# A change to a kernel

A Trainium2 kernel in Tile. Each change is traced through the code before it is run; then its result is given, and at the end why.

## The inputs

The reference program's inputs, by name, type and shape:

~~~text
x: float32 [3327, 256]
adj: float32 [3327, 3327]
L0_gnn_W: float32 [256, 256]
L0_gnn_b: float32 [256]
L0_ffn_Wg: float32 [8, 256]
L0_ffn_bg: float32 [8]
L0_ffn_W1: float32 [8, 1024, 256]
L0_ffn_b1: float32 [8, 1024]
L0_ffn_W2: float32 [8, 256, 1024]
L0_ffn_b2: float32 [8, 256]
L1_gnn_W_proj: float32 [256, 256]
L1_gnn_b_proj: float32 [256]
L1_gnn_W_gcn: float32 [256, 256]
L1_gnn_b_gcn: float32 [256]
L1_ffn_router_w: float32 [8, 256]
L1_ffn_w1: float32 [8, 256, 256]
L1_ffn_b1: float32 [8, 256]
L1_ffn_w2: float32 [8, 256, 256]
L1_ffn_b2: float32 [8, 256]
~~~

## The kernel

This version passes the check below. Parts that the changes do not touch are left out, as marked.

~~~python
from contextlib import ExitStack, nullcontext
from types import SimpleNamespace
import concourse.bass as bass
import concourse.tile as tile
from concourse import mybir
from concourse._compat import with_exitstack
from concourse.bass import ds, ts
from concourse.masks import make_identity
F32 = mybir.dt.float32
BF16 = mybir.dt.bfloat16
I32 = mybir.dt.int32
AF = mybir.ActivationFunctionType
ALU = mybir.AluOpType
AX = mybir.AxisListType
PSUM = bass.MemoryType.PSUM
SP = mybir.EngineType.SP
PE = mybir.EngineType.PE
DVE = mybir.EngineType.DVE
N = 3327
P = 128
NT = 26
NP = NT * P
D = 256
DC = D // P
E = 8
H = 1024
PW = 256
NPAN = NP // PW
NCHUNK = 2
CJ = NT // NCHUNK
RING = 6
PIECE = CJ * PW
TOPK = 700
GROUP = 32
TINY = 1e-30
EPS = 1e-5
K = 2
SB = 256
SG = SB // P
AWAY = 4 * SB
PAIRS_MAX = K * NP // SB
SINGLES = E
WT, ID = D, D + 1
RW = D + 2
SPARE = K * NP
EARLY_PANS = 8, 9
EARLY = 8
LATE_PAIRS = PAIRS_MAX - EARLY
LATE = LATE_PAIRS + SINGLES
YROWS = SPARE + (LATE + E) * SB
FIXED = (4, 6)
def late_order(fixed, spread):
    gap = LATE_PAIRS // fixed if spread else LATE_PAIRS + 1
    order = []
    for q in range(LATE_PAIRS):
        order.append(q)
        if (q + 1) % gap == 0 and (q + 1) // gap <= fixed:
            order.append(LATE_PAIRS + (q + 1) // gap - 1)
    return order + [q for q in range(LATE_PAIRS, LATE) if q not in order]
BEHIND, LAST_BEHIND = 5, 11
BEGUN, FIRST_TILES, MORE_TILES = 12, 14, 22
WARM = 54
TIERS = 3
PLAN_ROOM = {
# ... lines 65 to 67 left out
HALF = CJ * P
PARTS = [(0, 4), (4, 3), (7, 3), (10, 3)]
SIDE = 2
UNITS = (
# ... lines 72 to 74 left out
BLK = {"wide": 2048, "xT": 512, "narrow": 512, "xT_arms": 512}
# ... lines 76 to 89 left out
def places_of(loads, ends, free):
    at = {}
    for i, q in enumerate(loads):
        at[q] = free[i] if i < RING else at[ends[i - RING]]
    return at, [at[q] for q in ends[len(loads) - RING :]]
LOADS, ENDS = zip(*(piece_orders(u, side) for u, side in zip(UNITS, (SIDE, 0))))
AT0, BLOCKS0 = places_of(LOADS[0], ENDS[0], list(range(RING)))
AT1, BLOCKS1 = places_of(LOADS[1], ENDS[1], [BLOCKS0[i] for i in (4, 5, 0, 1, 2, 3)])
FOURS = [(t, min(4, NT - t)) for t in range(0, NT, 4)]
# ... lines 99 to 123 left out
):
    nc = tc.nc
    const = ctx.enter_context(tc.tile_pool(name="const", bufs=1))
    state = ctx.enter_context(tc.tile_pool(name="state", bufs=1))
    work = ctx.enter_context(tc.tile_pool(name="work", bufs=3))
    dram = ctx.enter_context(tc.tile_pool(name="dram", bufs=1, space=bass.MemoryType.DRAM))
    psh = ctx.enter_context(tc.tile_pool(name="psh", bufs=2, space=PSUM))
    psy = ctx.enter_context(tc.tile_pool(name="psy", bufs=4, space=PSUM))
    pst = ctx.enter_context(tc.tile_pool(name="pst", bufs=2, space=PSUM))
    x = state.tile([P, NT, D], F32, name="x")
    s = state.tile([P, NT, D], F32, name="s")
    ring = [state.tile([P, PIECE], F32, name=f"ring{i}") for i in range(RING)]
    pad = state.tile([P, 4 * HALF], F32, name="pad")
    cum = state.tile([P, NT + 1, E], BF16, name="cum")
    piece_at = dict(AT0)
    def piece(pan, k):
        return ring[piece_at[pan, k]].rearrange("p (c w) -> p c w", w=PW)
# ... lines 141 to 147 left out
    def blk(name, n):
        at = blk_places[name][blk_at[name] % len(blk_places[name])]
        blk_at[name] += 1
        return pad[:, at : at + n]
    proj_sb = const.tile([P, DC, D], F32, name="proj_sb")
    gates = []
    def turn_gate(w):
        g = dram.tile([E, D], F32, name=f"gate{len(gates)}")
        with nc.allow_non_contiguous_dma("a few thousand elements"):
            d = nc.sync.dma_start(out=g.rearrange("e d -> d e"), in_=w)
        gates.append(g)
        return d
    def load_tokens(t, n):
        nc.sync.dma_start(out=x[:, t : t + n, :], in_=x_in[:, t : t + n, :])
    def load_slice(pan, t, n):
        nc.sync.dma_start(out=piece(pan, 0)[:, t : t + n, :], in_=adjT[pan, 0, :, t : t + n, :])
# ... lines 164 to 172 left out
    ones_sq = const.tile([P, P], BF16, name="ones_sq")
    nc.gpsimd.memset(ones_sq, 1.0)
    warm = psy.tile([P, P], F32, name="ps_warm", tag="py")
    for _ in range(WARM):
        nc.tensor.matmul(warm, lhsT=ones_sq, rhs=ones_sq, start=True, stop=True)
    ident = const.tile([P, P], F32, name="ident")
    make_identity(nc, ident)
    ones = const.tile([P, 1], F32, name="ones")
    nc.gpsimd.memset(ones, 1.0)
    before = const.tile([P, P], BF16, name="before")
# ... lines 183 to 192 left out
    lower = const.tile([P, E, E], F32, name="lower")
    nc.gpsimd.memset(lower, 0.0)
    upto = const.tile([P, E, E], F32, name="upto")
# ... lines 196 to 200 left out
    which = const.tile([P, K, E], F32, name="which")
    for k in range(K):
        nc.gpsimd.memset(which[:, k, :], float(k))
    count_i = work.tile([P, LATE_PAIRS], I32, name="wide_i", bufs=1)
    nc.gpsimd.iota(count_i, pattern=[[1, LATE_PAIRS]], base=0, channel_multiplier=0)
    blocks = const.tile([P, LATE_PAIRS], F32, name="blocks")
    nc.gpsimd.tensor_copy(blocks, count_i)
    def counting(name, n, step):
        f = const.tile([P, n], F32, name=name)
        nc.gpsimd.tensor_scalar(f, blocks[:, 0:n], float(step), None, ALU.mult)
        return f
# ... lines 212 to 215 left out
    ids_i = work.tile([P, NT, K], I32, name="wide_i", bufs=1)
    nc.gpsimd.iota(ids_i, pattern=[[K * P, NT], [1, K]], base=0, channel_multiplier=K)
    ids = const.tile([P, NT, K], F32, name="ids")
    nc.gpsimd.tensor_copy(ids, ids_i)
    spare_i = work.tile([P, LATE, SG], I32, name="wide_i", bufs=1)
    nc.gpsimd.iota(spare_i, pattern=[[SB, LATE], [P, SG]], base=SPARE, channel_multiplier=1)
    spare = const.tile([P, LATE, SG], F32, name="spare")
    nc.gpsimd.tensor_copy(spare, spare_i)
    slot_i = work.tile([P, SG], I32, name="wide_i", bufs=1)
    nc.gpsimd.iota(slot_i, pattern=[[P, SG]], base=-AWAY, channel_multiplier=1)
    slot = const.tile([P, SG], F32, name="slot")
    nc.gpsimd.tensor_copy(slot, slot_i)
    early_table = const.tile([P, 2, EARLY], I32, name="early_table")
    done = const.tile([P, E], F32, name="done")
    rows_written, early_rows, outputs, last_product, last_y = [], [], [], [], []
    after = mybir.DependencyInfo(mybir.DependencyClass.Sync, mybir.DependencyReason.DATA)
    def follow(later, earlier):
        for o in earlier:
            tc.add_manual_dep(later.ins, o.ins.name, after, reason="same rows of DRAM")
    def behind(instructions):
        if instructions and any(i is instructions[-1].ins for i in nc.cur_bb.bb.instructions):
            return tc.issue_after(instructions[-1].ins)
        return nullcontext()
    def by_feature(name, w, t=None):
        if t is None:
            t = const.tile([P, DC, w.shape[1]], F32, name=name)
        nc.gpsimd.dma_start(out=t, in_=w.rearrange("(c p) n -> p c n", p=P))
        return t
    def on_all_partitions(name, b):
        t = const.tile([P, b.shape[1]], F32, name=name)
        nc.gpsimd.dma_start(out=t, in_=b.partition_broadcast(P))
        return t
    def plain(name, a):
        t = const.tile(list(a.shape), F32, name=name)
        nc.gpsimd.dma_start(out=t, in_=a)
        return t
    gnn_b_sb = const.tile([P, D], F32, name="gnn_b_sb")
    f0_bg_sb = on_all_partitions("f0_bg_sb", f0_bg[0:1, :])
    gate = state.tile([P, E, D], F32, name="gate")
    def load_gate(g):
        nc.gpsimd.dma_start(
            out=gate.rearrange("p e d -> p (e d)"),
            in_=g.rearrange("e d -> (e d)").unsqueeze(0).partition_broadcast(P),
        )
    last_normalized, last_shift = [], []
    def statistics(t0, n, kept=None):
        mv, guess = kept or (
            work.tile([P, n, 2], F32, name="ln_mv"), work.tile([P, n], I32, name="ln_guess")
        )
        for g in range(n):
            st = work.tile([P, 6], F32, name="ln_st")
            nc.vector.bn_stats(out=st, in_=x[:, t0 + g, :])
            nc.vector.bn_aggr(out=mv[:, g, :], in_=st)
        ve = work.tile([P, n], F32, name="ln_ve")
        nc.vector.tensor_scalar(ve, mv[:, :, 1], EPS, None, ALU.add)
        nw = work.tile([P, n], F32, name="ln_nw")
# ... lines 272 to 275 left out
        for _ in range(3):
# ... lines 277 to 280 left out
    def shifted(mv, rs, n):
        shift = work.tile([P, n], F32, name="ln_shift")
        last_shift[:] = [nc.vector.scalar_tensor_tensor(
            shift, mv[:, :, 0], -1.0, rs, ALU.mult, ALU.mult
        )]
        return shift
    def scaled(out, t, g, rs, shift):
        nc.scalar.activation(
            out, x[:, t, :], AF.Identity, bias=shift[:, g : g + 1], scale=rs[:, g : g + 1]
        )
    def layernorm(t0, n, stats=None, at=0, xn=None):
        mv, rs = stats or statistics(t0, n)
        if xn is None:
            xn = work.tile([P, n, K, RW], F32, name="xn")
        for g in range(n):
            last_normalized[:] = [nc.vector.tensor_scalar(
                xn[:, g, 0, 0:D], x[:, t0 + g, :], mv[:, at + g, 0:1], rs[:, at + g : at + g + 1],
                ALU.subtract, ALU.mult,
            )]
        return xn
    def by_features(xn, n, name="xnT"):
        return turned_tiles([xn[:, g, 0, :] for g in range(n)], name)
    def turned_tiles(tiles, name):
        n = len(tiles)
        xnT = work.tile([P, DC, n * P], F32, name=name, bufs=2)
        pt = pst.tile([P, DC, n * P], F32, name="pt", tag="pt")
        for g in range(n):
            for c in range(DC):
                nc.tensor.transpose(pt[:, c, ts(g, P)], tiles[g][:, ts(c, P)], ident)
        nc.scalar.copy(xnT, pt)
        return xnT
    def node_features(i, lhsT, w_sb):
        ps = psy.tile([P, D], F32, name="ps_s", tag="py")
        for c in range(DC):
            nc.tensor.matmul(
                ps, lhsT=lhsT[:, c, :], rhs=w_sb[:, c, :], start=(c == 0), stop=(c == DC - 1)
            )
        nc.scalar.copy(s[:, i, :], ps)
    def add_relu(x_tile, ps, b_sb):
        t = work.tile([P, D], F32, name="gnn_t", bufs=2)
        nc.vector.tensor_tensor(t, ps, b_sb, ALU.add)
        nc.vector.scalar_tensor_tensor(x_tile, t, 0.0, x_tile, ALU.max, ALU.add)
    def filtered(a):
        nc.vector.scalar_tensor_tensor(a, a, 0.0, a, ALU.max, ALU.mult)
        nc.scalar.activation(a, a, AF.Tanh)
    last_piece, output_loads = [], []
    waiting_pieces = []
    def expect(loads):
        waiting_pieces[:] = loads
    def load_pieces(n, prepare=None, earlier=()):
        for _ in range(min(n, len(waiting_pieces))):
            pan, k = waiting_pieces.pop(0)
            a = piece(pan, k)
            with behind(earlier):
                d = nc.sync.dma_start(out=a, in_=adjT[pan, k])
            last_piece[:] = [d]
            if prepare:
                prepare(pan, k, a)
    def aggregate(b_sb, prepare, after):
        load_pieces(RING - 2 * NCHUNK, prepare)
        for pan in range(NPAN):
            chunks = [piece(pan, k) for k in range(NCHUNK)]
            ps = [psy.tile([P, D], F32, name="ps_g", tag="py") for _ in range(PW // P)]
            for k in range(NCHUNK):
                for it in range(PW // P):
                    for c in range(CJ):
                        j = k * CJ + c
                        nc.tensor.matmul(
                            ps[it],
                            lhsT=chunks[k][:, c, ts(it, P)],
                            rhs=s[:, j, :],
                            start=(j == 0),
                            stop=(j == NT - 1),
                        )
            for it in range(PW // P):
# ... lines 356 to 358 left out
    def half(k, h):
        return s[:, k * CJ : (k + 1) * CJ, ts(h, P)]
    def sum_features():
        b11, b12, b21, b22 = (half(k, h) for k in range(2) for h in range(2))
        t3, t2, t4, t1 = half_sums
        nc.vector.tensor_tensor(t1, b11, b12, ALU.subtract)
        nc.vector.scalar_tensor_tensor(t2, t1, -1.0, b22, ALU.mult, ALU.subtract)
        nc.vector.scalar_tensor_tensor(t4, t2, -1.0, b21, ALU.mult, ALU.subtract)
        nc.vector.tensor_tensor(t3, b22, b12, ALU.subtract)
    def product(ps, b, a, first=True, hooks=()):
        hooks = dict(hooks)
        for c in range(CJ):
            nc.tensor.matmul(
                ps, lhsT=b[:, c, :], rhs=a[:, c, :], start=(first and c == 0),
                stop=(c == CJ - 1), skip_group_check=not first,
            )
            if c in hooks:
                hooks[c]()
    def add_pieces(out, other):
        for lo, n in PARTS:
            part = slice(lo, lo + n)
            nc.vector.tensor_tensor(out[:, part, :], out[:, part, :], other[:, part, :], ALU.add)
    def aggregate_first(b_sb, w, w_sb, begin, count, route, listed, freed):
        sums, waiting, copied, counts = {}, [], [], []
        units = UNITS[0]
        def start(pan):
            sums[pan] = [psy.tile([P, PW], F32, name="ps_g", tag="py") for _ in range(DC)]
        def add(pan, j):
            for c in range(DC):
                nc.tensor.matmul(
                    sums[pan][c],
                    lhsT=s[:, j, ts(c, P)],
                    rhs=piece(pan, j // CJ)[:, j % CJ, :],
                    start=(j == 0),
                    stop=(j == NT - 1),
                )
        def weigh(pan, g, it):
            ps = psh.tile([P, D], F32, name="ps_o", tag="ph")
            for c in range(DC):
                nc.tensor.matmul(
                    ps, lhsT=g[:, c, ts(it, P)], rhs=w_sb[:, c, :], start=(c == 0),
                    stop=(c == DC - 1),
                )
            add_relu(x[:, pan * (PW // P) + it, :], ps, b_sb)
        def finish():
            if not waiting:
                return
            todo = list(waiting)
            waiting.clear()
            if todo[0][0] < NPAN - 1:
                listed()
            for pan, g in todo:
                for it in range(PW // P):
                    weigh(pan, g, it)
            if todo[0][0] == NPAN - 1:
                listed()
            for _ in route([pan for pan, _ in todo]):
                pass
        def finishing():
            todo = [(pan, g, it) for pan, g in waiting for it in range(PW // P)]
            pans = [pan for pan, _ in waiting]
            waiting.clear()
            hooks = {}
            for i, q in enumerate(todo):
                hooks[1 + i * 12 // len(todo)] = lambda q=q: weigh(*q)
            return hooks, pans
        def sums_of():
            return work.tile([P, DC, PW], F32, name="xnT", bufs=2)
        def copy(out, ps):
            copied.append(nc.scalar.copy(out, ps))
        def count_next():
            if counts:
                count(*counts.pop(0), copied)
        def loads(n):
            for _ in range(n):
                counts.extend(waiting_pieces[:1])
                load_pieces(1)
        def free(pan, k):
            if waiting_pieces:
                loads(1)
            else:
                freed(pan, k)
        def rest(pan, first, hooks=(), behind_=BEHIND):
            hooks = dict(hooks)
            for j in range(first, NT):
                add(pan, j)
                if j == first + behind_:
                    finish()
                if j in hooks:
                    hooks[j]()
            g = sums_of()
            for c in range(DC):
                copy(g[:, c, :], sums[pan][c])
            waiting.append((pan, g))
        def pair(p1, p2, ps_x, ps_q, ps_b, ps_z):
            a11, a12, a21, a22 = (piece(pan, k) for pan in (p1, p2) for k in range(NCHUNK))
            b11, b21, b22 = half(0, 0), half(1, 0), half(1, 1)
            t3, t2, t4, t1 = half_sums
            hooks, pans = finishing()
            product(ps_x, b11, a11, hooks=hooks)
            g1, g2 = sums_of(), sums_of()
            copy(g1[:, 0, :], ps_x)
# ... lines 461 to 465 left out
            copy(g2[:, 0, :], ps_q)
            routing = route(pans)
            next(routing)
            add_pieces(a22, a11)
            count_next()
            product(ps_b, b21, a12)
            nc.vector.tensor_tensor(g1[:, 0, :], g1[:, 0, :], ps_b, ALU.add)
            add_pieces(a12, a22)
            next(routing)
            product(ps_z, t1, a21)
            copy(g2[:, 1, :], ps_z)
# ... lines 477 to 488 left out
            )
            for _ in routing:
                pass
            free(p1, 0)
            waiting.extend([(p1, g1), (p2, g2)])
# ... lines 494 to 497 left out
        with tc.issue_after(last_piece[0].ins):
            turn_gate(f0_wgT)
        loads(2)
        with tc.issue_after(last_piece[0].ins):
            turn_gate(f1_rT)
        for pan in range(SIDE):
            start(pan)
        for j in range(0, CJ, 2):
            for pan in range(SIDE):
                for i in range(j, min(j + 2, CJ)):
                    add(pan, i)
        for _ in range(SIDE):
            count_next()
        for pan in range(SIDE):
            free(pan, 0)
        for pan in range(SIDE):
# ... lines 514 to 516 left out
            count_next()
            rest(pan, CJ)
            free(pan, 1)
        for _ in range(NCHUNK * SIDE):
            count_next()
        banks = [psy.tile([P, PW], F32, name="ps_g", tag="py") for _ in range(4)]
        for u in units[SIDE:-1]:
            begin(u[0])
            pair(*u, *banks)
            banks.append(banks.pop(0))
        sums[NPAN - 1] = banks[0:2]
        for _ in range(NCHUNK):
            count_next()
        rest(NPAN - 1, 0, {CJ: layer0.turn_first}, LAST_BEHIND)
        return finish
    def rows_of(a, t0, n):
        return a[t0 * P : (t0 + n) * P, :].rearrange("(n p) d -> p n d", p=P)
    def scores(xns, n, all_n=None):
        sc = work.tile([P, all_n or n, E], F32, name="rt_sc", bufs=2)
        for g in range(n):
            xn = xns[g // 2][:, g % 2, 0, 0:D]
            for e in range(E):
                product = work.tile([P, D], F32, name="rt_product", bufs=1)
                nc.vector.scalar_tensor_tensor(
                    product, xn, 1.0, gate[:, e, :], ALU.mult, ALU.mult,
                    accum_out=sc[:, g, e : e + 1],
                )
        return sc
    def scores_by_product(xnT, n, w_sb, sc=None):
        pg = pst.tile([P, n, E], F32, name="pg", tag="pt")
        for g in range(n):
            for c in range(DC):
                nc.tensor.matmul(
                    pg[:, g, :],
                    lhsT=xnT[:, c, ts(g, P)],
                    rhs=w_sb[:, c, :],
                    start=(c == 0),
                    stop=(c == DC - 1),
                )
        if sc is None:
            sc = work.tile([P, n, E], F32, name="rt_sc", bufs=2)
        nc.vector.tensor_copy(sc, pg)
        return sc
    def top_two(sc, n):
        mine = sc.unsqueeze(3).to_broadcast([P, n, E, E])
        others = sc.unsqueeze(2).to_broadcast([P, n, E, E])
        gt = work.tile([P, n, E, E], F32, name="rt_gt", bufs=1)
        eq = work.tile([P, n, E, E], F32, name="rt_eq", bufs=1)
# ... lines 565 to 570 left out
        rank = work.tile([P, n, E], F32, name="rt_rank", bufs=2)
        nc.vector.tensor_reduce(rank, gt, AX.X, ALU.add)
        both = work.tile([P, n, E], BF16, name="rt_both", bufs=2)
        nc.vector.tensor_scalar(both, rank, float(K), None, ALU.is_lt)
        sel = work.tile([P, n, K, E], F32, name="rt_sel", bufs=2)
# ... lines 576 to 580 left out
        )
        return sel, chosen(sel, sc, n), both
    def chosen(sel, values, n):
        m = work.tile([P, n, K, E], F32, name="rt_m", bufs=2)
        nc.vector.tensor_tensor(
            m, sel, values.unsqueeze(2).to_broadcast([P, n, K, E]), ALU.mult
        )
        v = work.tile([P, n, K], F32, name="rt_v", bufs=2)
        nc.vector.tensor_reduce(v, m, AX.X, ALU.add)
        return v
    def weights(sc, n, bias=None, now=False):
        if bias is not None:
            nc.vector.tensor_tensor(sc, sc, bias.unsqueeze(1).to_broadcast([P, n, E]), ALU.add)
        sel, top, both = top_two(sc, n)
        d = work.tile([P, n], F32, name="rt_d", bufs=2)
        nc.vector.tensor_tensor(d, top[:, :, 1], top[:, :, 0], ALU.subtract)
        if now:
            nc.scalar.activation(d, d, AF.Exp)
            return sel, both, shares(d, n)
        return sel, both, d
    def shares(d, n):
        w = work.tile([P, n, K], F32, name="rt_w", bufs=2)
        nc.vector.tensor_scalar(w[:, :, 0], d, 1.0, None, ALU.add)
        nc.vector.reciprocal(w[:, :, 0], w[:, :, 0])
        nc.vector.tensor_tensor(w[:, :, 1], w[:, :, 0], d, ALU.mult)
        return w
    def normalized(t, n, on_scalar=False):
        stats = statistics(t, n)
        if not on_scalar:
            return [layernorm(t + at, 2, stats, at) for at in range(0, n, 2)]
        shift = shifted(*stats, n)
        xns = [work.tile([P, 2, K, RW], F32, name="xn") for _ in range(0, n, 2)]
        for g in range(n):
            scaled(xns[g // 2][:, g % 2, 0, 0:D], t + g, g, stats[1], shift)
        return xns
    routed = []
    def list_waiting():
        while routed:
            list_tokens(*routed.pop(0))
    def list_tokens(xns, sel, both, w, t0, n, xlist, group):
        if group == "0":
            nc.scalar.activation(w, w, AF.Exp)
        for i, xn in enumerate(xns):
            at = 2 * i
            nc.gpsimd.tensor_copy(xn[:, :, 1, 0:D], xn[:, :, 0, 0:D])
            nc.gpsimd.tensor_copy(xn[:, :, :, ID], ids[:, t0 + at : t0 + at + 2, :])
        pr = pst.tile([P, n, E], F32, name="pr", tag="pt")
# ... lines 628 to 632 left out
        if group == "0":
            w = shares(w, n)
        for i, xn in enumerate(xns):
            nc.gpsimd.tensor_copy(xn[:, :, :, WT], w[:, 2 * i : 2 * i + 2, :])
        row = work.tile([P, n, E], F32, name="rt_row", bufs=2)
# ... lines 638 to 640 left out
        idx = work.tile([P, n * K], I32, name="rt_idx", bufs=2)
        nc.vector.tensor_copy(idx, chosen(sel, row, n).rearrange("p n k -> p (n k)"))
        for g in range(n):
            for k in range(K):
                q = g * K + k
                row_ = xns[g // 2][:, g % 2, k, :]
                d = scatter(xlist, idx[:, q : q + 1], row_, "rows" + group)
                tc.declare_no_dep(d.ins, group="early" + group, reason="not rows of full blocks")
                rows_written.append(d)
    def scatter(a, index, rows_, group):
        d = nc.gpsimd.indirect_dma_start(
            out=a[:, :],
            out_offset=bass.IndirectOffsetOnAxis(ap=index, axis=0),
            in_=rows_,
            in_offset=None,
        )
        tc.declare_no_dep(d.ins, group=group, reason="all have rows of their own")
        tc.add_to_no_dep_group(group, d.ins)
        return d
    def tokens(routed, name="pl_cnt"):
        pc = pst.tile([P, E], F32, name="pc", tag="pt")
        nc.tensor.matmul(pc, lhsT=ones_sq, rhs=cum[:, routed, :], start=True, stop=True)
        cnt = work.tile([P, E], F32, name=name, bufs=1)
        nc.vector.tensor_copy(cnt, pc)
        return cnt
    room = []
    def temporary(name, *dims):
        if not room:
            t = work.tile([P, *dims], F32, name=name, bufs=1)
            return t
        free, places = room
        n = 1
        for d in dims:
            n *= d
        at = places.setdefault(name, sum(PLAN_ROOM[q] for q in places))
        assert n <= PLAN_ROOM[name]
        t = free[:, at : at + n]
        return t.rearrange("p (a b) -> p a b", b=dims[1]) if len(dims) == 2 else t
    def parts_of(cnt, less, name):
        nr = rows.shape[1]
        lim = work.tile([P, E], F32, name="pl_lim", bufs=1)
        nc.vector.tensor_scalar(lim, cnt, float(-less), None, ALU.add)
        more = work.tile([P, E, nr], F32, name="pl_more", bufs=1)
# ... lines 684 to 689 left out
        nb = work.tile([P, E], F32, name=name, bufs=1)
        nc.vector.tensor_reduce(nb, more, AX.X, ALU.add)
        return nb
    def by_tier(a):
        return a.rearrange("p (r e) -> p r e", e=E)
    def steps(nb, n):
        nv = nb.shape[1]
        tiers = nv // E
        ee = work.tile([P, tiers, E, E], F32, name="pl_ee", bufs=1)
# ... lines 699 to 705 left out
        end = work.tile([P, nv], F32, name="pl_end", bufs=1)
# ... lines 707 to 719 left out
    def in_tiers(nb, base, tiers):
        nbt = work.tile([P, tiers * E], F32, name="pl_nbt", bufs=1)
        baset = work.tile([P, tiers * E], F32, name="pl_baset", bufs=1)
# ... lines 723 to 738 left out
    def ids_and_leads(v, nb, base, size):
        nv = nb.shape[1]
        nc.vector.memset(v, 1.0)
        for r in range(E, nv, E):
            nc.vector.memset(v[:, 0, r - 1 : r], float(1 - E))
        lead = v[:, 1, 0 : nv - 1]
        nc.vector.scalar_tensor_tensor(
            lead, nb[:, 0 : nv - 1], float(size), base[:, 0 : nv - 1], ALU.mult, ALU.add
        )
        nc.vector.tensor_tensor(lead, lead, base[:, 1:nv], ALU.subtract)
    def taken(out, nb, end, room):
        nc.vector.tensor_tensor(out, nb, end, ALU.subtract)
        nc.vector.tensor_scalar(out, out, float(room), 0.0, ALU.add, ALU.max)
        nc.vector.tensor_tensor(out, out, nb, ALU.min)
    def sums_before(past, v, n, m):
        nv = v.shape[2]
        sums = work.tile([P, m, n], F32, name="pl_sums", bufs=1)
        for q in range(m):
            tmp = temporary("pl_tmp", n, nv)
            nc.vector.tensor_tensor(
                tmp, past, v[:, q, :].unsqueeze(1).to_broadcast([P, n, nv]), ALU.mult
            )
            nc.vector.tensor_reduce(sums[:, q, :], tmp, AX.X, ALU.add)
        return sums
    def plan_early(pans):
# ... lines 764 to 767 left out
        v = work.tile([P, 3, 2 * E], F32, name="pl_v", bufs=1)
        ids_and_leads(v, nb2, base2, SB)
        sums = sums_before(past, v, EARLY, 2)
        row = work.tile([P, EARLY], F32, name="pl_row", bufs=1)
# ... lines 772 to 776 left out
        took2 = work.tile([P, 2 * E], F32, name="pl_took2", bufs=1)
        taken(took2, nb2, end, EARLY)
        nc.vector.tensor_tensor(done, took2[:, 0:E], took2[:, E:], ALU.add)
    def plan(place=None):
# ... lines 781 to 795 left out
        took3 = work.tile([P, TIERS * E], F32, name="pl_took3", bufs=1)
        taken(took3, nbt, end, LATE_PAIRS)
        took = work.tile([P, E], F32, name="pl_took", bufs=1)
# ... lines 799 to 801 left out
        base = work.tile([P, E], F32, name="pl_base", bufs=1)
# ... lines 803 to 807 left out
        singles_f = work.tile([P, 1], F32, name="pl_singles_f", bufs=1)
# ... lines 809 to 811 left out
    def usual(covered, small, tier=None):
        most = work.tile([P, 1], F32, name="pl_most", bufs=1)
        ok = work.tile([P, 1], F32, name="pl_ok", bufs=1)
        for i, (tiles, rows_) in enumerate(covered):
# ... lines 816 to 829 left out
        flag = work.tile([P, 1], I32, name="pl_flag", bufs=1)
        nc.vector.tensor_copy(flag, ok)
        return nc.values_load(flag[0:1, 0:1], min_val=0, max_val=1)
    def places(cnt, nb, base, size, starts_, n, at, table, own, aside):
        nv = nb.shape[1]
        end, past = steps(nb, n)
        last = work.tile([P, nv], F32, name="pl_last", bufs=1)
# ... lines 837 to 844 left out
        v = work.tile([P, 3, nv], F32, name="pl_v", bufs=1)
# ... lines 846 to 850 left out
        row = work.tile([P, n], F32, name="pl_row", bufs=1)
# ... lines 852 to 854 left out
        first = work.tile([P, n], F32, name="pl_first", bufs=1)
# ... lines 856 to 862 left out
        used = work.tile([P, n], F32, name="pl_used", bufs=1)
# ... lines 864 to 878 left out
    def experts(xlist, ys, group, fixed, n_hidden, func, w1T, b1, w2T, b2, copy, order_of_places, kept=None,
# ... lines 880 to 897 left out
        def expert(t, late, engines):
            table, col = late[0] if t >= EARLY else early_table, col_of(t)
            if known and t >= EARLY:
                if col < known[0]:
                    return col % E
                if known[1] and engines != [SP]:
                    return known[1][col - known[0]]
            return nc.values_load(table[0:1, 0, col : col + 1], engines=engines, min_val=0, max_val=E - 1)
        def know(n):
            known[:] = [n, None]
        def know_rest(late):
            _, known[1] = nc.values_load_multi_w_load_instructions(
                late[0][0:1, 0, known[0] : LATE_PAIRS + fixed], engines=[PE, DVE], min_val=0,
                max_val=E - 1,
            )
        def col_of(t):
            return t if t < EARLY else order[t - EARLY]
        def groups_of(t):
            return SG if t < EARLY or order[t - EARLY] < LATE_PAIRS else 1
        def load(late):
            with behind([b[0] for b in loaded[-1:]]):
                load_one(late)
# ... lines 920 to 924 left out
            def view(name):
                q, at, n = where[name]
                return ring[order_of_places[(base + q) % RING]][:, at : at + n]
# ... lines 928 to 962 left out
        def turned(xb, n, place=None):
            pt = psh.tile([P, DC, n * P], F32, name="ptb", tag="ph")
            for g in range(n):
                for c in range(DC):
                    nc.tensor.transpose(pt[:, c, ts(g, P)], xb[:, g, ts(c, P)], ident)
            xT = blk("xT", DC * SB) if place is None else place
            xT = xT.rearrange("p (c b) -> p c b", c=DC)
            xT = xT[:, :, 0 : n * P]
            copy(xT, pt)
            return xT
        def halves(a, k, i):
            return a[:, k * hc_n // 2 : (k + 1) * hc_n // 2, ts(i, P)]
        def prepare(t):
# ... lines 976 to 988 left out
            tokens_ = [
                work.tile([P, DC, 2 * P], F32, name=name, bufs=2).rearrange(
# ... lines 991 to 995 left out
        def weighed_bias(t):
            xb, bb2 = loaded[t][1], loaded[t][5]
            y = blk("narrow", SG * D).rearrange("p (g d) -> p g d", d=D)
            with behind(last_hidden):
                for g in range(SG):
                    nc.scalar.activation(y[:, g, :], bb2, AF.Copy, scale=xb[:, g, WT : WT + 1])
            return y
        def difference(sums, hT):
            a11, a21 = halves(hT, 0, 0), halves(hT, 0, 1)
            nc.vector.tensor_tensor(sums[1][2], a11, a21, ALU.subtract)
        def first(xT, w1, bb1, n, sums=None):
            hT = blk("narrow" if kept else "wide", hc_n * SB)
            hT = hT.rearrange("p (c b) -> p c b", b=SB)[:, :, 0 : n * P]
            for hc in range(hc_n):
                ps = psh.tile([P, n * P], F32, name="ps_h", tag="ph")
# ... lines 1011 to 1024 left out
        def place_of(t, late):
            xb, col, n = loaded[t][1], col_of(t), groups_of(t)
            index = work.tile([P, SG], I32, name="index", bufs=6)[:, 0:n]
            with behind(last_y):
                if t < EARLY:
                    nc.vector.tensor_copy(index, xb[:, :, ID])
                else:
                    _, own, aside = late[0:3]
                    index_f = index.bitcast(F32)
                    nc.vector.tensor_tensor(index_f, xb[:, :, ID], own[:, col, 0:n], ALU.mult)
                    nc.vector.tensor_tensor(index, index_f, aside[:, col, 0:n], ALU.add)
            return index
        def put(y, index, g):
            d = scatter(ys, index[:, g : g + 1], y[:, g, :], "outputs" + group)
            tc.declare_no_dep(d.ins, group="read" + group, reason="not rows read by then")
            outputs.append(d)
        def second_seven(t, late, hT, sums, y):
# ... lines 1042 to 1049 left out
            ps_x, ps_q, ps_b, ps_z = (
                psy.tile([P, P], F32, name="ps_y", tag="py") for _ in range(4)
            )
            def multiply(ps, a, b, first=True):
                for c in range(hc_n // 2):
                    last_product[:] = [nc.tensor.matmul(
                        ps, lhsT=a[:, c, :], rhs=b[:, c, :], start=(first and c == 0),
                        stop=(c == hc_n // 2 - 1), skip_group_check=not first,
                    )]
            def put_in(g, half_, ps):
                part = y[:, g, ts(half_, P)]
                last_y[:] = [nc.vector.scalar_tensor_tensor(
                    part, ps, xb[:, g, WT : WT + 1], part, ALU.mult, ALU.add
                )]
# ... lines 1064 to 1080 left out
        def second(t, late, hT):
# ... lines 1082 to 1090 left out
            else:
                if not several:
                    wide = blk("wide", H // P * SB)
                    for at in range(0, H // P * SB, SG * D):
                        y = wide[:, at : at + SG * D]
                        several.append(y.rearrange("p (g d) -> p g d", d=D))
                y = several.pop(0)
            for g in range(n):
                ps = psy.tile([P, D], F32, name="ps_y", tag="py")
# ... lines 1100 to 1112 left out
        ready = {}
        def turn_first():
            ready[0] = turned(loaded[0][1], groups_of(0))
        always = EARLY + LATE_PAIRS + fixed
        ahead = {}
        def prepare_next():
            t = len(started)
            ahead[t] = prepare(t)
        def step(late, end=always, place=None, between=None):
            t = len(started)
            started.append(t)
            while len(loaded) < min(t + RING // places, end):
                load(late)
            if t not in ready:
# ... lines 1127 to 1132 left out
            if between:
                with behind(last_hidden):
                    between()
            if t + 1 < min(len(loaded), end):
                ready[t + 1] = turned(loaded[t + 1][1], groups_of(t + 1), place)
            if sums:
# ... lines 1139 to 1141 left out
        def steps_to(late, stop):
            while len(started) < stop:
                step(late, max(stop, always))
        def rest(late):
            steps_to(late, always)
            n_singles = nc.values_load(late[3][0:1, 0:1], min_val=0, max_val=SINGLES)
            with tc.If(n_singles > fixed):
                steps_to(late, total)
        def tiers_done():
            return EARLY + order.index(E - 1) + 1
        def state():
            several.clear()
            return list(started), list(loaded), dict(ready), list(outputs)
        def back_to(old):
            several.clear()
            started[:], loaded[:], outputs[:] = old[0], old[1], old[3]
            known.clear()
            ready.clear()
            ready.update(old[2])
        return SimpleNamespace(
            load=load, step=step, rest=rest, loaded=loaded, steps_to=steps_to, started=started,
            state=state, back_to=back_to, know=know, know_rest=know_rest,
            turn_first=turn_first, prepare_next=prepare_next, tiers_done=tiers_done(), always=always,
        )
    def load_outputs(yt, ys, t0, n, written, group=None):
        d = nc.sync.dma_start(
            out=yt,
            in_=ys[t0 * P * K : (t0 + n) * P * K, :].rearrange(
                "(n p k) d -> p n (k d)", p=P, k=K
            ),
        )
        follow(d, written)
        if group:
            tc.add_to_no_dep_group(group, d.ins)
        output_loads.append(d)
    def add_loaded(yt, t0, n):
        x_t = x[:, t0 : t0 + n, :]
        for k in range(K):
            nc.vector.tensor_tensor(x_t, x_t, yt[:, :, k * D : (k + 1) * D], ALU.add)
    def add_outputs(yt, ys, t0, n):
        load_outputs(yt, ys, t0, n, outputs)
        add_loaded(yt, t0, n)
    xlist0 = dram.tile([E * NP, RW], F32, name="xlist0")
    xlist1 = dram.tile([E * NP, RW], F32, name="xlist1")
    ys0 = dram.tile([YROWS, D], F32, name="ys0")
    ys1 = dram.tile([YROWS, D], F32, name="ys1")
    positive = const.tile([P, NPAN, PW // GROUP, NCHUNK], F32, name="positive")
    below = const.tile([P, 1], F32, name="below")
    nc.gpsimd.memset(below, -TINY)
    nc.gpsimd.memset(cum[:, 0, :], 0.0)
    def fill(*lists):
        with tc.issue_after(last_piece[0].ins):
            room_ = work.tile([P, DC, 2 * P], F32, name="h2T", bufs=2).rearrange("p c n -> p (c n)")
# ... lines 1195 to 1217 left out
            layernorm(t0, n0, xn=s[:, t0 : t0 + n0, :].unsqueeze(2))
            continue
        with behind(last_shift):
            mv, rs = statistics(t0, n0)
            shift = shifted(mv, rs, n0)
        for g in range(n0):
            scaled(s[:, t0 + g, :], t0 + g, g, rs, shift)
    g1_wg_sb = const.tile([P, DC, D], F32, name="g1_wg_sb")
    f1_r_sb = const.tile([P, DC, E], F32, name="f1_r_sb")
    f1_b1_sb = const.tile(list(f1_b1.shape), F32, name="f1_b1_sb")
    g1_bp_sb = const.tile(list(g1_bp.shape), F32, name="g1_bp_sb")
    for t, w in [
        (gnn_b_sb, g0_b[0:1, :].partition_broadcast(P)),
        (g1_wg_sb, g1_wg.rearrange("(c p) n -> p c n", p=P)),
        (f1_r_sb, f1_rT.rearrange("(c p) n -> p c n", p=P)),
        (f1_b1_sb, f1_b1),
        (g1_bp_sb, g1_bp),
    ]:
        follow(nc.gpsimd.dma_start(out=t, in_=w), last_normalized)
    def count(pan, k, copied):
        for i in range(PW // GROUP):
            sign = work.tile([P, CJ, GROUP], BF16, name="sign", bufs=1)
            with behind(copied):
                nc.scalar.activation(
                    sign, piece(pan, k)[:, :, ts(i, GROUP)], AF.Sign, bias=below,
                    accum_out=positive[:, pan, i, k : k + 1],
                )
    layer0 = experts(
        xlist0, ys0, "0", FIXED[0], H, AF.Relu, f0_w1T, f0_b1, f0_w2T, f0_b2,
        nc.scalar.copy, BLOCKS0, seven=range(3, EARLY + LATE_PAIRS + FIXED[0] - 1),
    )
    def tiles_of(pans):
        return pans[0] * (PW // P), len(pans) * (PW // P)
    def route0(pans):
        if pans[0] == 0:
            load_gate(gates[0])
        t, n = tiles_of(pans)
        xns = normalized(t, n, on_scalar=n == 4)
        yield
        sc = scores(xns, n)
        yield
        routed.append((xns, *weights(sc, n, f0_bg_sb), t, n, xlist0, "0"))
    def listed0():
        if not routed or len(routed) == 1 and routed[0][4] == 0:
            return
        last = routed[-1][4] + routed[-1][5]
        list_waiting()
        if last == EARLY_PANS[0] * (PW // P):
            plan_early(EARLY_PANS[0])
    freed = []
    def freed0(pan, k):
        freed.append((pan, k))
        if len(freed) % NCHUNK == 0:
            layer0.load(None)
    def begin(pan):
        if pan in (1, 8):
            fill(xlist0 if pan == 1 else xlist1)
    finish_last = aggregate_first(gnn_b_sb, g0_w, proj_sb, begin, count, route0, listed0, freed0)
    layer0.step(None, between=finish_last)
    layer0.step(None)
    with tc.issue_after(last_product[0].ins):
        list_waiting()
    by_feature(None, g1_wp, proj_sb)
    nc.gpsimd.dma_start(out=gnn_b_sb, in_=g1_bg[0:1, :].partition_broadcast(P))
    ng = NPAN * PW // GROUP
    pc = pst.tile([1, ng * NCHUNK], F32, name="pcr", tag="pt")
    nc.tensor.matmul(
        pc, lhsT=ones, rhs=positive.rearrange("p n i k -> p (n i k)"), start=True, stop=True
    )
    sums = const.tile([1, ng], F32, name="most_sums")
    nc.vector.tensor_reduce(sums, pc.rearrange("o (n k) -> o n k", k=NCHUNK), AX.X, ALU.add)
    most_all = const.tile([1, 1], F32, name="most_all")
# ... lines 1290 to 1293 left out
    most_int = const.tile([1, 1], I32, name="most_int")
    nc.vector.tensor_copy(most_int, most_all)
    late = plan(positive.rearrange("p n i k -> p (n i k)"))
    layer0.steps_to(late, layer0.tiers_done)
    written = list(outputs)
    layer0.steps_to(late, layer0.always - 5)
    in_s = s.rearrange("p n d -> p (n d)")
    at = BEGUN * K * D
    layer0.step(late, place=in_s[:, at : at + DC * SB])
    first_usual = usual(
        [(BEGUN, late[4][:, E : 2 * E])],
        [(late[5][0:1, :], FIXED[0]), (most_all, TOPK + 0.5)],
    )
    before_branch, rows_before = layer0.state(), list(rows_written)
    begun_stats = (
        const.tile([P, BEGUN, 2], F32, name="begun_mv"), const.tile([P, BEGUN], I32, name="begun_rs")
    )
    begun = []
    for t, n in FOURS:
        if t < BEGUN:
            yt = in_s[:, t * K * D : (t + n) * K * D]
            begun.append((yt.rearrange("p (n d) -> p n d", n=n), t, n))
    def add_begun():
        for b in begun:
            add_loaded(*b)
# ... lines 1319 to 1322 left out
    def turned_pairs():
        for i, (t0, n0) in enumerate(FOURS):
            yt = ring[outputs_at[i % NCHUNK]][:, 0 : n0 * K * D]
            yt = yt.rearrange("p (n d) -> p n d", n=n0)
            with behind(normal):
# ... lines 1328 to 1332 left out
                for at in range(0, n0, 2):
                    xn = layernorm(t0 + at, 2, stats, t0 + at if t0 < BEGUN else at)
                    xnT = by_features(xn, 2)
                    if at + 2 == n0:
                        normal.append(last_normalized[0])
                    yield t0 + at, xnT
    def second_features(t, xnT):
        n = 2
        h2T = work.tile([P, DC, n * P], F32, name="h2T", bufs=2)
        for oc in range(DC):
            ps = psh.tile([P, n * P], F32, name="ps_p", tag="ph")
            for c in range(DC):
                nc.tensor.matmul(
                    ps,
                    lhsT=proj_sb[:, c, ts(oc, P)],
                    rhs=xnT[:, c, :],
                    start=(c == 0),
                    stop=(c == DC - 1),
                )
            h2 = nc.scalar.activation(h2T[:, oc, :], ps, AF.Tanh, bias=g1_bp_sb[:, oc : oc + 1])
        second.append(h2)
        for g in range(n):
            node_features(t + g, h2T[:, :, ts(g, P)], g1_wg_sb)
    def between():
        load_gate(gates[1])
# ... lines 1358 to 1360 left out
        for pair in turned_pairs():
            waiting.append(pair)
            if len(waiting) > 1:
                second_features(*waiting.pop(0))
        second_features(*waiting.pop(0))
# ... lines 1366 to 1370 left out
        for pan in range(ahead):
            n_loads = len(begun) + (NCHUNK if pan == 0 else 0)
            load_pieces(NCHUNK, filter_behind, output_loads[0:n_loads])
    def filter_chunk(pan, k, a):
        with behind(normal if pan == ahead else ()):
            nc.vector.tensor_scalar(a, a, 0.0, None, ALU.max)
        nc.scalar.activation(a, a, AF.Square)
        nc.scalar.activation(a, a, AF.Tanh)
    def filter_behind(pan, k, a):
        first = pan == 0 and k == 0
        with tc.issue_after(normal[-2 if first else -1].ins):
            nc.vector.tensor_scalar(a, a, 0.0, None, ALU.max)
        with tc.issue_after(second[-3 if first else -2].ins):
            for q in range(4):
                part = a.rearrange("p c w -> p (c w)")[:, ts(q, PIECE // 4)]
                nc.scalar.activation(part, part, AF.Square)
                nc.scalar.activation(part, part, AF.Tanh)
    w2_all = in_s[:, 0 : E * DC * D].rearrange("p (e c d) -> p e c d", e=E, c=DC)
    def new_layer1():
        return experts(
            xlist1, ys1, "1", FIXED[1], D, AF.Gelu, f1_w1, f1_b1, f1_w2, f1_b2,
            nc.scalar.copy, BLOCKS1, kept=(EARLY // 2, w2_all, gate, f1_b1_sb),
        )
    def after1(layer1, pan):
        t, n = tiles_of([pan])
        list_waiting()
        xns = normalized(t, n)
        sc = scores(xns, n) if pan < NPAN - 1 else scores_by_product(by_features(xns[0], n), n, f1_r_sb)
        routed.append((xns, *weights(sc, n, now=True), t, n, xlist1, "1"))
        x_t = x[:, t : t + n, :]
        nc.gpsimd.tensor_tensor(x_t, x_t, xns[0][:, :, 0, 0:D], ALU.add)
        if pan == EARLY_PANS[1]:
            plan_early(EARLY_PANS[1])
        if NPAN - 3 <= pan < NPAN - 1:
            for _ in range(NCHUNK):
                layer1.load(None)
    def panels1(layer1, turn=False):
        def after(pan):
            if pan < NPAN - 1:
                after1(layer1, pan)
                if turn and pan == NPAN - 2:
                    layer1.turn_first()
            else:
                list_waiting()
        return after
# ... lines 1416 to 1429 left out
    def finish(groups):
        for i, (t, n) in enumerate(groups):
            yt = ring[i % RING][:, 0 : n * K * D].rearrange("p (n d) -> p n d", n=n)
            add_outputs(yt, ys1, t, n)
            nc.scalar.dma_start(out=rows_of(out, t, n), in_=x[:, t : t + n, :])
    with tc.If(first_usual > 0) as arms:
# ... lines 1436 to 1460 left out
        with tc.If(second_usual > 0) as inner:
            layer1.know(2 * E)
            waiting, asked, added, k = [], [], [], 0
            def store_added(until):
                while added and added[0][1] <= until:
                    t, n = added.pop(0)[0]
                    nc.scalar.dma_start(out=rows_of(out, t, n), in_=x[:, t : t + n, :])
            while len(layer1.started) < layer1.always:
# ... lines 1469 to 1478 left out
                if waiting and at > waiting[0][1] + (1 if k < FIRST_TILES // 2 else 2):
                    tiles, _, written = waiting.pop(0)
                    yt = ring[k % RING][:, PIECE - 2 * K * D :].rearrange("p (n d) -> p n d", n=2)
                    load_outputs(yt, ys1, *tiles, written, "read1")
                    asked.append((yt, tiles, at))
                    k += 1
                if at in (EARLY + E, EARLY + 2 * E):
                    tiles = range(0, FIRST_TILES, 2) if at == EARLY + E else range(FIRST_TILES, MORE_TILES, 2)
                    waiting.extend(((t, 2), at, list(outputs)) for t in tiles)
            assert not waiting
            store_added(at)
# ... lines 1490 to 1503 left out
    with arms.Else():
# ... lines 1505 to 1515 left out
        with tc.If(most_reg > TOPK) as many:
            with tc.tile_pool(name="topk", bufs=1) as tk:
# ... lines 1518 to 1529 left out
def topk_rows(tc, pool, places, psy, pst, adj, s, x, b_sb, ident, filtered, add_relu):
# ... lines 1531 to 1535 left out
    with tc.For_i(0, NT, 1) as i:
        nc.sync.dma_start(out=f, in_=adj[ts(i, P), :])
        filtered(f)
        thr = pool.tile([P, 1], I32, name="thr")
        nc.vector.memset(thr, 0)
        cand = pool.tile([P, 1], I32, name="cand")
        cnt = pool.tile([P, 1], F32, name="cnt_k")
        enough = pool.tile([P, 1], I32, name="enough")
# ... lines 1544 to 1553 left out
        room = pool.tile([P, 1], F32, name="room")
# ... lines 1555 to 1557 left out
        lim = pool.tile([P, 1], F32, name="lim")
        nc.vector.memset(lim, 0.0)
        cand_l = pool.tile([P, 1], F32, name="cand_l")
        fits = pool.tile([P, 1], F32, name="fits")
# ... lines 1562 to 1574 left out
        for j in range(0, NT, 2):
            pt = pst.tile([P, 2, P], F32, name="ptk", tag="pt")
# ... lines 1577 to 1579 left out
        ps = psy.tile([P, D], F32, name="ps_k", tag="py")
# ... lines 1581 to 1605 left out
):
# ... lines 1607 to 1609 left out
    def columns(b, n):
        b = np.asarray(b)
        return np.moveaxis(b.reshape(*b.shape[:-1], n, P), -1, 0)
# ... lines 1613 to 1640 left out
    for name, a in arrays.items():
        a = np.ascontiguousarray(a)
        feeds[f"in_{name}"] = a
        args.append(
            nc.dram_tensor(
# ... lines 1646 to 1648 left out
    args.append(nc.dram_tensor("out_x", (NP, D), F32, kind="ExternalOutput").ap())
# ... lines 1650 to 1654 left out
~~~

## The check

Each version is built for the chip and then run in the instruction-level simulator with its race detector on. The run must end, and the outputs must be finite and agree with the reference within bounds. A version can fail by a data race, a semaphore race, a deadlock, NaN or inf, wrong values, a read of memory that it has not written, or a refusal by the build. The simulator fills memory that was never written with NaN and refuses most reads of bytes that still belong to an earlier tile. Tile gives a tile its slot at its first write; tiles of one tag take their slots in the order in which the code first writes them, while other ready work may be reordered; a deadlock over slots is found when the kernel is built. The race detector takes semaphore waits and drains, with what follows from them, as order. Queue order serves between TensorE's matmuls and transposes, except in the row-tile case below; on another engine it does not order a compute instruction's write after an earlier compute instruction's read, whatever the distance. It also counts as data races, when nothing orders them, two engines on one PSUM bank and 32-partition quadrant, reads included; two matmuls from different row tiles of one tiling mode into one bank and quadrant; and two Pool instructions in which different Q7 cores both read or both write the same 16 partitions, the cores being counted from each operand's start partition. A wait on an engine's compute instruction covers its earlier compute instructions. Most reads of SBUF or PSUM bytes last written under another tensor's name are refused, padding included.

## Change 1, to the kernel above

~~~diff
--- before.py
+++ after.py
@@ -412,7 +412,18 @@
                     weigh(pan, g, it)
             if todo[0][0] == NPAN - 1:
                 listed()
-            for _ in route([pan for pan, _ in todo]):
+            routing = route([pan for pan, _ in todo])
+            if len(todo) == 1:
+                for _ in routing:
+                    pass
+            else:
+                next(routing)
+                last_pair.append(routing)
+        last_pair = []
+        def turn_last_pair():
+            next(last_pair[0])
+        def score_last_pair():
+            for _ in last_pair[0]:
                 pass
         def finishing():
             todo = [(pan, g, it) for pan, g in waiting for it in range(PW // P)]
@@ -527,13 +538,14 @@
         sums[NPAN - 1] = banks[0:2]
         for _ in range(NCHUNK):
             count_next()
-        rest(NPAN - 1, 0, {CJ: layer0.turn_first}, LAST_BEHIND)
+        hooks = {CJ: layer0.turn_first, CJ + 7: turn_last_pair, NT - 1: score_last_pair}
+        rest(NPAN - 1, 0, hooks, LAST_BEHIND)
         return finish
     def rows_of(a, t0, n):
         return a[t0 * P : (t0 + n) * P, :].rearrange("(n p) d -> p n d", p=P)
-    def scores(xns, n, all_n=None):
-        sc = work.tile([P, all_n or n, E], F32, name="rt_sc", bufs=2)
-        for g in range(n):
+    def scores(xns, n, tiles=None):
+        sc = work.tile([P, n, E], F32, name="rt_sc", bufs=2)
+        for g in tiles or range(n):
             xn = xns[g // 2][:, g % 2, 0, 0:D]
             for e in range(E):
                 product = work.tile([P, D], F32, name="rt_product", bufs=1)
@@ -1224,12 +1236,14 @@
             scaled(s[:, t0 + g, :], t0 + g, g, rs, shift)
     g1_wg_sb = const.tile([P, DC, D], F32, name="g1_wg_sb")
     f1_r_sb = const.tile([P, DC, E], F32, name="f1_r_sb")
+    f0_wg_sb = const.tile([P, DC, E], F32, name="f0_wg_sb")
     f1_b1_sb = const.tile(list(f1_b1.shape), F32, name="f1_b1_sb")
     g1_bp_sb = const.tile(list(g1_bp.shape), F32, name="g1_bp_sb")
     for t, w in [
         (gnn_b_sb, g0_b[0:1, :].partition_broadcast(P)),
         (g1_wg_sb, g1_wg.rearrange("(c p) n -> p c n", p=P)),
         (f1_r_sb, f1_rT.rearrange("(c p) n -> p c n", p=P)),
+        (f0_wg_sb, f0_wgT.rearrange("(c p) n -> p c n", p=P)),
         (f1_b1_sb, f1_b1),
         (g1_bp_sb, g1_bp),
     ]:
@@ -1254,7 +1268,13 @@
         t, n = tiles_of(pans)
         xns = normalized(t, n, on_scalar=n == 4)
         yield
-        sc = scores(xns, n)
+        if pans[-1] == NPAN - 2:
+            xnT = by_features(xns[0], 2, "h2T")
+            yield
+            sc = scores([None] + xns[1:], n, range(2, n))
+            scores_by_product(xnT, 2, f0_wg_sb, sc[:, 0:2, :])
+        else:
+            sc = scores(xns, n)
         yield
         routed.append((xns, *weights(sc, n, f0_bg_sb), t, n, xlist0, "0"))
     def listed0():
~~~

### Trace

1. The diff, hunk by hunk.
 - `finish()`: for one waiting panel the `routing` generator is drained. For two it is advanced once and kept in `last_pair`. `turn_last_pair` and `score_last_pair` are added.
 - `rest(NPAN - 1, ...)`: hooks at j = 13, 20 and 25 instead of 13 alone.
 - `scores`: `all_n` gives way to `tiles`; it touches tags `rt_sc` and `rt_product`.
 - New const `f0_wg_sb` [128, 2, 8] F32, with one more Pool-queue DMA in the load loop.
 - `route0`: for `pans[-1] == 11`, tiles 0 and 1 go through `by_features` (tag `h2T`, PSUM tag `pt`) and `scores_by_product` (PSUM tag `pt`). Tiles 2 and 3 stay on VectorE.

2. Which calls of `finish` see one or two panels? NPAN = 3328 / 256 = 13 and SIDE = 2. `rest(0, 13)` calls it at j = 18 with `waiting` empty, so it returns. `rest(1, 13)` calls it with `[(0, g)]`, length 1, and drains. Panel 1 is taken by `finishing()` in the first pair. Each `pair` leaves two panels for the next `finishing()`. The last pair leaves two for `rest(12, 0)`, where j = 0 + 11 calls `finish` with length 2. `tiles_of` requires consecutive panels, and panels 2 to 11 make five pairs, so the kept generator is for [10, 11]. The call through `finish_last` sees `[(12, g)]`, length 1. `last_pair` is thus filled exactly once, before hook 20. The name is bound when `aggregate_first` runs past its assignment, before any call of `finish`.

3. Do the generator advances line up? For [10, 11], `next(routing)` at j = 11 runs `normalized` and stops at the first `yield`. Hook 20 runs `by_features` and stops at the yield inside the `if`. Hook 25 computes the scores, passes the outer yield and reaches `routed.append`. The loop `range(first, NT)` includes 25. In `pair`, the two `next(routing)` calls and the final loop serve generators with `pans[-1]` of at most 9, which have two yields as before. No StopIteration can arise.

4. Is the pair listed at the right time? At j = 11, `listed()` runs before `route`, since `todo[0][0]` is 10; it lists panels 8 and 9. For panel 12, `todo[0][0] == NPAN - 1` calls `listed()` after `weigh` and before `route([12])`. By then hook 25 has appended the [10, 11] entry. Its `last` is 24, so `plan_early` (16) is not triggered again. The late append is therefore still in time.

5. `xn` slots: three. The pair [10, 11] first writes two at j = 11, after the list of [8, 9] was traced. Panel 12 first writes one, after `listed()` has traced the scatters that free the pair's tiles. That order is what it was, and the new readers (transposes, scores) come before those scatters. No slot waits on an instruction behind it.

6. Indices in `scores([None] + xns[1:], n, range(2, n))`: n = 4 and `tiles` is range(2, 4), which is truthy. `xns[g // 2]` for g = 2 and 3 is element 1, the real second tile; `None` is never indexed. `sc` is [128, 4, 8]; rows 2 and 3 are written by `accum_out`. `scores_by_product(..., sc[:, 0:2, :])` takes the given view and `nc.vector.tensor_copy(sc, pg)` writes [128, 2, 8] from [128, 2, 8]. All four rows are written before `weights` adds `f0_bg_sb`. The other printed callers pass only `(xns, n)`, so losing `all_n` breaks none of them.

7. Are the transposes legal? `tiles[g][:, ts(c, P)]` reads columns 0..255 of a 258-wide row. Those columns were written by `scaled(xns[g // 2][:, g % 2, 0, 0:D], ...)`, and WT and ID are outside the reads. `pt` is 2 × 256 fp32, which is 2048 bytes, one bank. All operands start at partition 0 with 128 rows, so there is a single row tile.

8. Does the new PE work disturb the open accumulation of panel 12? `sums[12]` lies in two `psy` banks. `pt` and `pg` are `pst` tiles, in banks of their own. The Trainium skill's PSUM page says that a first matmul clears written-bits only in its own bank and the quadrants it writes. In `pg`, g = 0 closes at c = 1 before g = 1 starts. The clear by g = 1 touches bits of a finished group, not its data.

9. Could tag `pt` (2 slots) deadlock? First writes in order are the `pr` tile of the list at j = 11, `pt` at j = 20, `pg` at j = 25, then `pr` for [10, 11]. `pt` is released by `nc.scalar.copy(xnT, pt)` and `pg` by the VectorE copy, and neither needs later PE work. The transposes at j = 20 need `scaled`, which needs statistics and `add_relu`, which need the `weigh` matmuls traced at j = 11. The chain points backwards on every engine. Part of `list_tokens` is left out; its printed `pr` allocation is unchanged.

10. Tag `h2T`, 2 slots of 2048 bytes: the new tile has the shape `[P, DC, 256]` already used there. Earlier holders are the `room_` tiles of `fill`, traced at panels 1 and 8, whose readers precede this copy. Parts of `fill` and `prepare` are left out. The printed `prepare` calls belong to steps, after this `rest`, and the new tile's last reader is the `pg` matmul at j = 25. Using `h2T` also keeps the two `xnT` slots for the panel sums: `g` of 12 needs one after `weigh` has read those of 10 and 11.

11. Who writes `f0_wg_sb`, and is it the right matrix? The Pool-queue DMA writes the whole tile from `f0_wgT.rearrange("(c p) n -> p c n", p=P)`. `turn_gate(f0_wgT)` already treats that input as [D, E], and `gate` carries the same numbers, so `rhs=w_sb[:, c, :]` pairs feature c·128 + p with its row. The DMA is traced long before hook 25, and the matmul waits on it through the tile. `follow(..., last_normalized)` ties it only to input normalization, already traced. Input DRAM is only read.

12. Are the values equal enough? Both ways are 256-term fp32 dot products of the same rows with the same weights; they differ only at rounding level. A top-two change needs a near-tie at rounding level among 256 tokens. Small risk, no certain error.

13. Space: 2 × 8 × 4 = 64 bytes per partition more. The total cannot be formed, because several tiles are left out; growth is small.

14. Neighbours: the scores moved later on VectorE still precede `weights` and the list. ScalarE's `xnT` copy at j = 20 precedes the copies of panel 12's sums, and its PSUM source is in another bank. `layer0.turn_first` stays at 13 with `psh` banks. Every new buffer is a Tile tile, so the waits are generated.

15. Weighing: no fault was found. The riskiest new access is the partial fill of `sc` from two sources, closed by `range(2, n)` together with `sc[:, 0:2, :]`. Next is the split generator, closed by hook `NT - 1` running before the `listed()` for panel 12. What remains is the unseen space margin and near-ties in routing. The forecast is a pass.

Verdict before the run: it passes the check (chance of passing: 87 in 100).

### Result

The version passed the check. It also gave the right result on a Trainium2 chip.

## Why change 1 passed

A near version read memory that it had not written, or went out of bounds:

~~~text
RuntimeError: Attempt to read data for sbuf tensor cum_84 (id: 15) accessed memory that's uninitialized
~~~

From that version to this one:

~~~diff
--- before.py
+++ after.py
@@ -421,6 +421,9 @@
                 last_pair.append(routing)
         last_pair = []
-        def route_last_pair():
-            next(last_pair[0], None)
+        def turn_last_pair():
+            next(last_pair[0])
+        def score_last_pair():
+            for _ in last_pair[0]:
+                pass
         def finishing():
             todo = [(pan, g, it) for pan, g in waiting for it in range(PW // P)]
@@ -536,5 +539,5 @@
         for _ in range(NCHUNK):
             count_next()
-        hooks = {CJ: layer0.turn_first, CJ + 7: route_last_pair, NT - 1: route_last_pair}
+        hooks = {CJ: layer0.turn_first, CJ + 7: turn_last_pair, NT - 1: score_last_pair}
         rest(NPAN - 1, 0, hooks, LAST_BEHIND)
         return finish
~~~

The likeliest break was the end of the split generator. For panels [10, 11] `route0` has three yields: after `normalized`, after `by_features` and after the scores. `finish` spends the first with `next(routing)` at j = 11, and hook 20 spends the second. Hook `NT - 1` must therefore pass the third and still run `routed.append(...)`. In this version `for _ in last_pair[0]: pass` drains the generator, so the append happens at j = 25. That is before panel 12's `finish` reaches `listed()`, which lists the pair.

The near version called `next(last_pair[0], None)` at both hooks. Its second call stops at the third yield, so `weights` and the append never run and tiles 20 to 23 are never listed. Their part of `cum` then likely stays unwritten; the lines that write it are left out. A later read of `cum` meets memory never filled. The message names `cum_84` as uninitialized, but not the reading instruction. The generator count comes from the code, and the refusal of unwritten bytes from the check.

The partial fill of `sc` holds through `range(2, n)` with `sc[:, 0:2, :]`.

The trace in hindsight. Step 3 decided it: it counted the three stops and found that hook 25 "passes the outer yield and reaches `routed.append`". Step 4 added that the append precedes the `listed()` for panel 12. The near version fails at exactly that point. Step 2's pairing up to [10, 11] leaned on `UNITS`, which is left out. Steps 9 and 10 leaned on unseen parts of `list_tokens`, `fill` and `prepare`, and step 13 could not form the space total. The result settles the slots, the space and the near-tie doubt of step 12 for this test's inputs; the chip's right result comes from its own run.

To carry over. When work in a generator is spread over hooks, count its yields on each branch against the advances, and check that the last advance runs the code after the final yield before its consumer is traced.
